# A change to a kernel

A Trainium2 kernel in Tile for eight cores. Each change is traced through the code before it is run; then its result is given, and at the end why.

## The inputs

From the reference program:

~~~python
kernel_name = 'mk_xattn_ffn_d1_seqx_r4_b64dce'
~~~

The reference program's inputs, by name, type and shape, before any split over the cores:

~~~text
x: bfloat16 [8, 512, 256]
ctx_1024: bfloat16 [8, 512, 256]
L0_xattn_Wq: bfloat16 [256, 256]
L0_xattn_bq: bfloat16 [256]
L0_xattn_Wk: bfloat16 [256, 256]
L0_xattn_bk: bfloat16 [256]
L0_xattn_Wv: bfloat16 [256, 256]
L0_xattn_bv: bfloat16 [256]
L0_xattn_Wo: bfloat16 [256, 256]
L0_xattn_bo: bfloat16 [256]
L0_ffn_W1: bfloat16 [8, 1024, 256]
L0_ffn_b1: bfloat16 [8, 1024]
L0_ffn_W2: bfloat16 [8, 256, 1024]
L0_ffn_b2: bfloat16 [8, 256]
~~~

## The kernel

This version passes the check below. Lines that stand in the diff are not repeated here, as marked.

~~~python
from concourse import bass, mybir
# ... lines 2 to 15 stand in the diff
        "x": (cores, None, None),
        "ctx_1024": (cores, None, None),
        "L0_ffn_W1": (cores, None, None),
        "L0_ffn_b1": (cores, None),
# ... lines 20 to 28 stand in the diff
    x_d, ctx_d = ins["x"], ins["ctx_1024"]
# ... lines 30 to 35 stand in the diff
        tc.psum_pool(name="ps", bufs=1) as ps,
# ... lines 37 to 46 stand in the diff
        wqn = sb.tile([128, 2, D], BF, name="wqn")
        wkn = sb.tile([128, 2, D], BF, name="wkn")
# ... lines 49 to 134 stand in the diff
            nc.vector.bn_aggr(mv1[:, c, :], st[:])
# ... lines 136 to 195 stand in the diff
                        start=True, stop=True,
# ... lines 197 to 327 stand in the diff
                rank = arm.logical % 8
                if rank == 0:
                    total = 0
                    for r in range(1, 8):
                        base = (arm.logical % 128) + r
                        total += get_cc_xor_peer_info(base, r, node_id_4=arm.node_id_4).peer_dma_mask.bit_count()
                    nc.sync.dma_start(out=outv[c, :, 0, :], in_=osb[c][:])
                    if c == 0:
                        cc.wait_entry_barrier(synchronizes=[r[:] for r in recv])
# ... lines 337 to 384 stand in the diff
~~~

## The check

Each version is built for the chip and then run in the instruction-level simulator with its race detector on. The run must end, and the outputs must be finite and agree with the reference within bounds. A version can fail by a data race, a semaphore race, a deadlock, NaN or inf, wrong values, a read of memory that it has not written, or a refusal by the build. The simulator fills memory that was never written with NaN and refuses most reads of bytes that still belong to an earlier tile. Tile gives a tile its slot at its first write; tiles of one tag take their slots in the order in which the code first writes them, while other ready work may be reordered; a deadlock over slots is found when the kernel is built.

## Change 1, to the kernel above

~~~diff
--- before.py
+++ after.py
@@ -2,14 +2,18 @@
 from concourse.replica_groups import get_cc_xor_peer_info
 BF = mybir.dt.bfloat16
 F32 = mybir.dt.float32
+I32 = mybir.dt.int32
 ACTF = mybir.ActivationFunctionType
 ALU = mybir.AluOpType
+AX = mybir.AxisListType
 ET = mybir.EngineType
 NH, HD, S, D, DI = 16, 16, 512, 256, 1024
 KT = 4
 NC = 4
-GU = 3
 LN_EPS = 1e-5
+HP = HD + 1
+SAFE_SQ = (4.0 * 60.0) ** 2
+IF_SLOT = 11
 def input_shard_spec():
     cores = ("core_a", "core_b", "hbm")
     return {
@@ -20,9 +24,14 @@
         "L0_ffn_W2": (cores, None, None),
         "L0_ffn_b2": (cores, None),
     }
-def _route_to_rank0(arm):
-    rank = arm.logical % 8
-    return get_cc_xor_peer_info(arm.logical % 128, rank, node_id_4=arm.node_id_4)
+def _unit_groups():
+    groups, u, k = [], 0, 0
+    while u < NC * NH:
+        n = min((2, 3)[k % 2], NC * NH - u)
+        groups.append(list(range(u, u + n)))
+        u += n
+        k += 1
+    return groups
 def kernel(tc, ins, outs):
     nc = tc.nc
     out = outs[0]
@@ -30,6 +39,7 @@
     wq_d, wk_d, wv_d, wo_d = (ins["L0_xattn_W" + k] for k in "qkvo")
     bq_d, bk_d, bv_d, bo_d = (ins["L0_xattn_b" + k] for k in "qkvo")
     w1_d, b1_d, w2_d, b2_d = (ins["L0_ffn_" + k] for k in ("W1", "b1", "W2", "b2"))
+    PE, ACT, DVE, POOL, SP = ET.PE, ET.Activation, ET.DVE, ET.Pool, ET.SP
     with (
         tc.sbuf_pool(name="sb", bufs=1) as sb,
         tc.sbuf_pool(name="wk", bufs=2) as wk,
@@ -37,10 +47,14 @@
     ):
         recv = [sb.tile([128, 7, D], BF, name=f"recv{c}") for c in range(NC)]
         osb = [sb.tile([128, D], BF, name=f"osb{c}") for c in range(NC)]
-        sc = [ps.tile([128, 3, 512], F32, name=f"sc{k}") for k in range(2)]
+        scb = [ps.tile([128, 512], F32, name=f"scb{k}") for k in range(0)]
+        scB = ps.tile([128, 2, 512], F32, name="scB")
+        scA = ps.tile([128, 3, 512], F32, name="scA")
+        sc = [scB, scA]
         pv = ps.tile([128, 512], F32, name="pv")
-        misc = ps.tile([128, 512], F32, name="misc")
-        def bank_bf(t):
+        m0 = ps.tile([128, 512], F32, name="m0")
+        m1 = ps.tile([128, 512], F32, name="m1")
+        def bf(t):
             return t.bitcast(BF)
         ctxn = sb.tile([128, KT, D], BF, name="ctxn")
         xn_nat = sb.tile([128, NC, D], BF, name="xn_nat")
@@ -49,86 +63,70 @@
         wvn = sb.tile([128, 2, D], BF, name="wvn")
         won = sb.tile([128, 2, D], BF, name="won")
         w1n = sb.tile([128, 8, D], BF, name="w1n")
+        w1c = sb.tile([128, 8, D], BF, name="w1c")
         w2n = sb.tile([128, 2, DI], BF, name="w2n")
-        qb_row = sb.tile([1, NH, 32], BF, name="qb_row")
-        kb_row = sb.tile([1, NH, 32], BF, name="kb_row")
-        brow = sb.tile([1, 3, D], BF, name="brow")
-        b1n = sb.tile([8, 128], BF, name="b1n")
-        nc.sync.dma_start(out=ctxn[:], in_=ctx_d[0].rearrange("(p t) d -> p t d", t=KT))
-        nc.scalar.dma_start(out=wkn[:], in_=wk_d[:, :].rearrange("(o p) d -> p o d", p=128))
-        nc.sync.dma_start(out=xn_nat[:], in_=x_d[0].rearrange("(p t) d -> p t d", t=NC))
-        nc.scalar.dma_start(out=wqn[:], in_=wq_d[:, :].rearrange("(o p) d -> p o d", p=128))
-        nc.sync.dma_start(out=wvn[:], in_=wv_d[:, :].rearrange("(o p) d -> p o d", p=128))
+        brow = sb.tile([22, 128], BF, name="brow")
         ident = sb.tile([128, 128], BF, name="ident")
         zer = sb.tile([128, 512], BF, name="zer")
-        ones = sb.tile([128, 128], BF, name="ones")
-        onesrow = sb.tile([1, 512], BF, name="onesrow")
+        wkT = sb.tile([128, 2, NH, 32], BF, name="wkT")
+        wqT = sb.tile([128, 2, NH, 32], BF, name="wqT")
+        v_aug = sb.tile([128, KT, NH, HP], BF, name="v_aug")
+        nhalf = sb.tile([128, NC], F32, name="nhalf")
+        blk = sb.tile([128, 4], BF, name="blk")
+        xv = x_d[0].rearrange("(p t) d -> p t d", t=NC)
+        w3 = lambda w: w[:, :].rearrange("(o p) d -> p o d", p=128)
+        nc.sync.dma_start(out=xn_nat[:, 0, :], in_=xv[:, 0, :])
+        nc.scalar.dma_start(out=ctxn[:], in_=ctx_d[0].rearrange("(p t) d -> p t d", t=KT))
+        nc.sync.dma_start(out=wkn[:], in_=w3(wk_d))
         nc.vector.memset(zer[:], 0.0)
-        nc.gpsimd.memset(qb_row[:], 0.0)
-        nc.gpsimd.memset(kb_row[:], 0.0)
-        nc.gpsimd.memset(kb_row[:, :, HD : HD + 1], 1.0)
-        nc.vector.memset(onesrow[:], 1.0)
-        nc.gpsimd.dma_start(out=kb_row[:, :, 0:HD], in_=bk_d[:].rearrange("(a h d) -> a h d", a=1, d=HD))
-        nc.gpsimd.dma_start(out=qb_row[:, :, 0:HD], in_=bq_d[:].rearrange("(a h d) -> a h d", a=1, d=HD))
+        nc.gpsimd.memset(brow[:], 0.0)
+        browp = brow[:].rearrange("r (j e) -> r j e", e=32)
+        nc.gpsimd.memset(browp[0:4, :, HD : HD + 1], 1.0)
         nc.gpsimd.memset(ident[:], 0.0)
         nc.gpsimd.affine_select(
             out=ident[:], in_=ident[:], compare_op=ALU.not_equal, fill=1.0, base=0,
             pattern=[[-1, 128]], channel_multiplier=1,
         )
-        wkT = sb.tile([128, 2, NH, 32], BF, name="wkT")
-        wqT = sb.tile([128, 2, NH, 32], BF, name="wqT")
-        nc.vector.memset(wkT[:], 0.0)
-        nc.vector.memset(wqT[:], 0.0)
-        nc.gpsimd.dma_start(out=brow[:, 0, :], in_=bv_d[:].rearrange("(a d) -> a d", a=1))
-        nc.gpsimd.dma_start(out=brow[:, 1, :], in_=bo_d[:].rearrange("(a d) -> a d", a=1))
-        nc.gpsimd.dma_start(out=brow[:, 2, :], in_=b2_d[0:1, :])
-        nc.gpsimd.dma_start(out=b1n[:], in_=b1_d[0].rearrange("(k p) -> k p", p=128))
-        nc.sync.dma_start(out=won[:], in_=wo_d[:, :].rearrange("(o p) d -> p o d", p=128))
+        nc.sync.dma_start(out=wqn[:], in_=w3(wq_d))
+        nc.scalar.dma_start(out=browp[0:4, :, 0:HD], in_=bk_d[:].rearrange("(g j d) -> g j d", j=4, d=HD))
+        nc.sync.dma_start(out=browp[4:8, :, 0:HD], in_=bq_d[:].rearrange("(g j d) -> g j d", j=4, d=HD))
+        nc.vector.memset(wkT[:, 0, :, :], 0.0)
+        nc.vector.memset(wkT[:, 1, :, :], 0.0)
+        nc.vector.memset(wqT[:, 0, :, :], 0.0)
+        nc.vector.memset(wqT[:, 1, :, :], 0.0)
+        nc.gpsimd.memset(nhalf[:], -0.5)
+        nc.sync.dma_start(out=wvn[:], in_=w3(wv_d))
+        nc.gpsimd.dma_start(out=xn_nat[:, 1:NC, :], in_=xv[:, 1:NC, :])
+        nc.sync.dma_start(out=brow[8:10, :], in_=bv_d[:].rearrange("(k p) -> k p", p=128))
+        nc.sync.dma_start(out=brow[10:12, :], in_=bo_d[:].rearrange("(k p) -> k p", p=128))
+        nc.sync.dma_start(out=brow[12:14, :], in_=b2_d[0].rearrange("(k p) -> k p", p=128))
+        nc.sync.dma_start(out=brow[14:22, :], in_=b1_d[0].rearrange("(k p) -> k p", p=128))
         nc.sync.dma_start(out=w2n[:], in_=w2_d[0].rearrange("(o p) d -> p o d", p=128))
+        nc.sync.dma_start(out=won[:], in_=w3(wo_d))
         nc.sync.dma_start(out=w1n[:], in_=w1_d[0].rearrange("(k p) d -> p k d", p=128))
-        v_aug = sb.tile([128, KT, NH, HD + 1], BF, name="v_aug")
-        nc.gpsimd.memset(v_aug[:], 1.0)
-        negmean = sb.tile([128, 128], BF, name="negmean")
-        nc.gpsimd.memset(negmean[:], -1.0 / D)
-        nc.gpsimd.memset(ones[:], 1.0)
-        def transpose_w(dst, wn):
-            for kb in range(2):
-                for o in range(2):
-                    nc.tensor.transpose(
-                        dst[:, kb * 256 + o * 128 : kb * 256 + (o + 1) * 128],
-                        wn[:, o, kb * 128 : (kb + 1) * 128], ident[:],
-                    )
         ctxT = sb.tile([128, 2, S], BF, name="ctxT")
-        ctxT_ps = bank_bf(sc[0][:, 0, :])
-        for kb in range(2):
-            for t in range(KT):
-                nc.tensor.transpose(
-                    ctxT_ps[:, kb * 512 + t * 128 : kb * 512 + (t + 1) * 128],
-                    ctxn[:, t, kb * 128 : (kb + 1) * 128], ident[:],
-                )
-        wkT_ps = bank_bf(sc[0][:, 1, :])[:, 0:512]
-        transpose_w(wkT_ps, wkn)
-        nc.scalar.copy(ctxT[:, 0, :], ctxT_ps[:, 0:512])
-        nc.vector.tensor_copy(
-            wkT[:, :, :, 0:HD], wkT_ps.rearrange("p (k h d) -> p k h d", k=2, d=HD)
-        )
-        nc.scalar.copy(ctxT[:, 1, :], ctxT_ps[:, 512:1024])
-        bcol_ps = misc[:, 0:8]
-        for k, row in enumerate((kb_row, qb_row)):
-            for g in range(4):
-                nc.tensor.matmul(
-                    bcol_ps[:, k * 4 + g : k * 4 + g + 1],
-                    row[:, 4 * g : 4 * g + 4, :].rearrange("a h d -> a (h d)"),
-                    onesrow[:, 0:1], start=True, stop=True,
-                )
-        bcol = sb.tile([128, 8], F32, name="bcol")
-        nc.vector.tensor_copy(bcol[:], bcol_ps)
+        qT = sb.tile([128, NC, 4, 128], BF, name="qT")
+        kT = sb.tile([128, 4, S], BF, name="kT")
+        bcol = sb.tile([128, 22], F32, name="bcol")
+        bcolb = sb.tile([128, 22], BF, name="bcolb")
+        mv1 = sb.tile([128, NC, 2], F32, name="mv1")
         ve1 = sb.tile([128, NC], F32, name="ve1")
-        nhalf = sb.tile([128, NC], F32, name="nhalf")
-        nc.gpsimd.memset(nhalf[:], -0.5)
-        mv1 = sb.tile([128, NC, 2], F32, name="mv1")
         rs1 = sb.tile([128, NC], F32, name="rs1")
         xln = sb.tile([128, NC, D], BF, name="xln")
+        xT = sb.tile([128, NC, 2, 128], BF, name="xT")
+        xbT = sb.tile([128, NC, 2, 128], BF, name="xbT")
+        wvT = sb.tile([128, 2, D], BF, name="wvT")
+        w2T = sb.tile([128, 8, D], BF, name="w2T")
+        wg = sb.tile([128, 2, 512], BF, name="wg")
+        ri = sb.tile([128, 2, 512], BF, name="ri")
+        bop = sb.tile([128, 2], F32, name="bop")
+        beffb = sb.tile([128, 2, 128], BF, name="beffb")
+        beff = sb.tile([128, D], F32, name="beff")
+        ksq = sb.tile([128, 4, S], BF, name="ksq")
+        qsq = sb.tile([128, NC, 4, 128], BF, name="qsq")
+        def tr(dst, src):
+            p = src.shape[0]
+            nc.tensor.transpose(dst, src, ident[0:p, 0:p])
         def ln1_stats(c):
             st = wk.tile([128, 6], F32, name="st1")
             nc.vector.bn_stats(st[:], xn_nat[:, c, :])
@@ -136,60 +134,47 @@
         def ln1_rstd(c0, c1):
             nc.vector.tensor_scalar(ve1[:, c0:c1], mv1[:, c0:c1, 1], LN_EPS, None, op0=ALU.add)
             nc.gpsimd.tensor_tensor(rs1[:, c0:c1], ve1[:, c0:c1], nhalf[:, c0:c1], op=ALU.pow)
-        def ln1_apply(c):
-            nc.vector.tensor_scalar(
+        def ln1_apply(c, eng):
+            eng.tensor_scalar(
                 xln[:, c, :], xn_nat[:, c, :], mv1[:, c, 0:1], rs1[:, c : c + 1],
                 op0=ALU.subtract, op1=ALU.mult,
             )
-        qT = sb.tile([128, NC, 4, 128], BF, name="qT")
-        kT = sb.tile([128, 4, S], BF, name="kT")
-        def q_project(c, tbank, pbank):
-            xT_ps = bank_bf(tbank)[:, 0:256]
-            for kb in range(2):
-                nc.tensor.transpose(
-                    xT_ps[:, kb * 128 : (kb + 1) * 128], xln[:, c, kb * 128 : (kb + 1) * 128], ident[:]
-                )
-            xT = wk.tile([128, 2, 128], BF, name="xT")
-            nc.vector.tensor_copy(xT[:], xT_ps.rearrange("p (k t) -> p k t", k=2))
-            for g in range(4):
-                for kb in range(2):
-                    nc.tensor.matmul(
-                        pbank[:, g * 128 : (g + 1) * 128],
-                        wqT[:, kb, 4 * g : 4 * g + 4, :].rearrange("p h d -> p (h d)"),
-                        xT[:, kb, :], start=kb == 0, stop=kb == 1,
-                    )
-            nc.vector.tensor_tensor(
-                qT[:, c, :, :], pbank.rearrange("p (g t) -> p g t", g=4),
-                bcol[:, 4:8].unsqueeze(2).to_broadcast([128, 4, 128]), op=ALU.add,
-            )
-        def k_project(g, pbank, eng):
+        def k_project(g, bank, act=False):
             for kb in range(2):
                 nc.tensor.matmul(
-                    pbank, wkT[:, kb, 4 * g : 4 * g + 4, :].rearrange("p h d -> p (h d)"),
+                    bank, wkT[:, kb, 4 * g : 4 * g + 4, :].rearrange("p h d -> p (h d)"),
                     ctxT[:, kb, :], start=kb == 0, stop=kb == 1,
                 )
-            if eng == "act":
-                nc.scalar.activation(kT[:, g, :], pbank, ACTF.Identity, bias=bcol[:, g : g + 1])
+            if act:
+                nc.scalar.activation(kT[:, g, :], bank, ACTF.Identity, bias=bcol[:, g : g + 1])
             else:
-                nc.vector.tensor_scalar(kT[:, g, :], pbank, bcol[:, g : g + 1], None, op0=ALU.add)
-        ln1_stats(0)
-        ln1_rstd(0, 1)
-        ln1_apply(0)
-        wqT_ps = bank_bf(sc[0][:, 2, :])[:, 0:512]
-        transpose_w(wqT_ps, wqn)
-        nc.scalar.copy(wqT[:, :, :, 0:HD], wqT_ps.rearrange("p (k h d) -> p k h d", k=2, d=HD))
-        k_project(0, sc[1][:, 0, :], "act")
-        q_project(0, pv[:], sc[1][:, 1, :])
-        n_units = NC * NH
-        groups = [list(range(i, min(i + GU, n_units))) for i in range(0, n_units, GU)]
+                nc.vector.tensor_scalar(kT[:, g, :], bank, bcol[:, g : g + 1], None, op0=ALU.add)
+        def q_mms(c, g, bank):
+            for kb in range(2):
+                nc.tensor.matmul(
+                    bank[:, g * 128 : (g + 1) * 128],
+                    wqT[:, kb, 4 * g : 4 * g + 4, :].rearrange("p h d -> p (h d)"),
+                    xT[:, c, kb, :], start=kb == 0, stop=kb == 1,
+                )
+        def q_evac(c, g0, g1, bank):
+            nc.vector.tensor_tensor(
+                qT[:, c, g0:g1, :], bank[:, g0 * 128 : g1 * 128].rearrange("p (g t) -> p g t", t=128),
+                bcol[:, 4 + g0 : 4 + g1].unsqueeze(2).to_broadcast([128, g1 - g0, 128]), op=ALU.add,
+            )
+        def q_project(c, bank):
+            for g in range(4):
+                q_mms(c, g, bank)
+            q_evac(c, 0, 4, bank)
+        groups = _unit_groups()
         NG = len(groups)
-        ex = {}
+        exr = [sb.tile([128, 3, 512], BF, name=f"ex{k}") for k in range(6)]
+        ex = [exr[i % 6] for i in range(NG)]
         def scores(i):
             for kt in range(KT):
                 for s, u in enumerate(groups[i]):
                     c, h = divmod(u, NH)
                     g, j = divmod(h, 4)
-                    r = slice(32 * j, 32 * j + HD + 1)
+                    r = slice(32 * j, 32 * j + HP)
                     nc.tensor.matmul(
                         sc[i % 2][:, s, kt * 128 : (kt + 1) * 128],
                         kT[r, g, kt * 128 : (kt + 1) * 128], qT[r, c, g, :],
@@ -197,131 +182,66 @@
                     )
         def expo(i):
             n = len(groups[i])
-            ex[i] = wk.tile([128, GU, 512], BF, name="ex", bufs=3)
             nc.scalar.activation(ex[i][:, 0:n, :], sc[i % 2][:, 0:n, :], ACTF.Exp, scale=0.25)
-        def pvmm(i, after_chunk):
-            for s, u in enumerate(groups[i]):
-                c, h = divmod(u, NH)
-                for kt in range(KT):
-                    nc.tensor.matmul(
-                        pv[:, h * (HD + 1) : (h + 1) * (HD + 1)],
-                        ex[i][:, s, kt * 128 : (kt + 1) * 128], v_aug[:, kt, h, :],
-                        start=kt == 0, stop=kt == KT - 1,
-                    )
-                if h == NH - 1:
-                    after_chunk(c)
-        wvT = sb.tile([128, 2, D], BF, name="wvT")
-        def v_setup():
-            wvT_ps = bank_bf(misc[:])[:, 0:512]
-            transpose_w(wvT_ps, wvn)
-            nc.vector.tensor_copy(wvT[:], wvT_ps.rearrange("p (k d) -> p k d", k=2))
-            for half, bank in enumerate((pv, misc)):
-                for t2 in range(2):
-                    t = half * 2 + t2
-                    o = bank[:, t2 * 256 : (t2 + 1) * 256]
-                    for kb in range(2):
-                        nc.tensor.matmul(
-                            o, ctxT[:, kb, t * 128 : (t + 1) * 128], wvT[:, kb, :],
-                            start=kb == 0, stop=False,
-                        )
-                    nc.tensor.matmul(o, onesrow[:, 0:128], brow[:, 0, :], start=False, stop=True)
-                nc.vector.tensor_copy(
-                    v_aug[:, half * 2 : half * 2 + 2, :, 0:HD],
-                    bank[:].rearrange("p (t h d) -> p t h d", t=2, d=HD),
+        group_of = {u: (i, s) for i, gr in enumerate(groups) for s, u in enumerate(gr)}
+        cn = [sb.tile([128, NH, HD], BF, name=f"cn{c}") for c in range(NC)]
+        pvv = pv[:, 0 : NH * HP].rearrange("p (h d) -> p h d", d=HP)
+        def pv_unit(u):
+            c, h = divmod(u, NH)
+            i, s = group_of[u]
+            for kt in range(KT):
+                nc.tensor.matmul(
+                    pv[:, h * HP : (h + 1) * HP],
+                    ex[i][:, s, kt * 128 : (kt + 1) * 128], v_aug[:, kt, h, :],
+                    start=kt == 0, stop=kt == KT - 1,
                 )
-        woT = sb.tile([128, 2, D], BF, name="woT")
-        w2T = sb.tile([128, 8, D], BF, name="w2T")
-        weff = sb.tile([128, 2, D], BF, name="weff")
-        wcT = sb.tile([128, 2, D], BF, name="wcT")
-        b1c = sb.tile([128, 8], BF, name="b1c")
-        beff_row = sb.tile([1, D], BF, name="beff_row")
-        beff = sb.tile([128, D], F32, name="beff")
-        xb = sb.tile([128, NC, D], F32, name="xb")
-        def wo_setup():
-            woT_ps = bank_bf(misc[:])[:, 0:512]
-            transpose_w(woT_ps, won)
-            nc.vector.tensor_copy(woT[:], woT_ps.rearrange("p (k d) -> p k d", k=2))
-            nc.tensor.matmul(misc[:, 0:256], onesrow[:, 0:128], brow[:, 1, :], start=True, stop=True)
-            for c in range(NC):
-                nc.vector.tensor_tensor(xb[:, c, :], misc[:, 0:256], xn_nat[:, c, :], op=ALU.add)
-        def w2_transpose(kh):
-            ps_ = bank_bf(misc[:])
-            for k in range(4):
-                for o in range(2):
-                    kk = kh * 4 + k
-                    nc.tensor.transpose(
-                        ps_[:, k * 256 + o * 128 : k * 256 + (o + 1) * 128],
-                        w2n[:, o, kk * 128 : (kk + 1) * 128], ident[:],
-                    )
-            for k2 in range(2):
-                nc.vector.tensor_copy(
-                    w2T[:, kh * 4 + 2 * k2 : kh * 4 + 2 * k2 + 2, :],
-                    ps_[:, k2 * 512 : (k2 + 1) * 512].rearrange("p (k d) -> p k d", k=2),
-                )
-        def weff_setup():
-            for ib in range(2):
-                for k in range(8):
-                    nc.tensor.matmul(
-                        misc[:, ib * 256 : (ib + 1) * 256], w1n[:, k, ib * 128 : (ib + 1) * 128],
-                        w2T[:, k, :], start=k == 0, stop=k == 7,
-                    )
-            nc.vector.tensor_copy(weff[:], misc[:].rearrange("p (k d) -> p k d", k=2))
-            for k in range(2):
-                nc.tensor.matmul(misc[:, 0:256], negmean[:], weff[:, k, :], start=k == 0, stop=k == 1)
+        def norm(c, h0, h1):
+            rc = wk.tile([128, NH], F32, name="rc")
+            nc.vector.reciprocal(rc[:, h0:h1], pvv[:, h0:h1, HD])
             nc.vector.tensor_tensor(
-                wcT[:], weff[:], misc[:, 0:256].unsqueeze(1).to_broadcast([128, 2, D]), op=ALU.add
-            )
-        def beff_setup():
-            b1_ps = bank_bf(misc[:])[:, 0:8]
-            nc.tensor.transpose(b1_ps, b1n[:], ident[0:8, 0:8])
-            nc.vector.tensor_copy(b1c[:], b1_ps)
-            for k in range(8):
-                nc.tensor.matmul(
-                    misc[0:1, 0:256], b1c[:, k : k + 1], w2T[:, k, :], start=k == 0, stop=False
-                )
-            nc.tensor.matmul(misc[0:1, 0:256], onesrow[:, 0:1], brow[:, 2, :], start=False, stop=True)
-            nc.vector.tensor_copy(beff_row[:], misc[0:1, 0:256])
-            nc.tensor.matmul(misc[:, 0:256], onesrow[:, 0:128], beff_row[:], start=True, stop=True)
-            nc.vector.tensor_copy(beff[:], misc[:, 0:256])
-        def tail(c, banks):
-            b0, b1, b2, b3 = banks
-            rc = wk.tile([128, NH], F32, name="rc")
-            pvv = pv[:, 0 : NH * (HD + 1)].rearrange("p (h d) -> p h d", d=HD + 1)
-            nc.vector.reciprocal(rc[:], pvv[:, :, HD])
-            cn = wk.tile([128, NH, HD], BF, name="cn")
-            nc.vector.tensor_tensor(
-                cn[:], pvv[:, :, 0:HD], rc[:].unsqueeze(2).to_broadcast([128, NH, HD]), op=ALU.mult
-            )
-            cnf = cn[:].rearrange("p h d -> p (h d)")
-            cT_ps = bank_bf(b0)[:, 0:256]
-            for kb in range(2):
-                nc.tensor.transpose(cT_ps[:, kb * 128 : (kb + 1) * 128], cnf[:, kb * 128 : (kb + 1) * 128], ident[:])
-            cT = wk.tile([128, 2, 128], BF, name="cT")
-            nc.vector.tensor_copy(cT[:], cT_ps.rearrange("p (k t) -> p k t", k=2))
-            for kb in range(2):
-                nc.tensor.matmul(b1[:, 0:256], cT[:, kb, :], woT[:, kb, :], start=kb == 0, stop=kb == 1)
-            x2 = wk.tile([128, D], BF, name="x2")
-            nc.vector.tensor_tensor(x2[:], b1[:, 0:256], xb[:, c, :], op=ALU.add)
-            zT_ps = bank_bf(b2)[:, 0:256]
-            for kb in range(2):
-                nc.tensor.transpose(zT_ps[:, kb * 128 : (kb + 1) * 128], x2[:, kb * 128 : (kb + 1) * 128], ident[:])
-            st = wk.tile([128, 6], F32, name="st2")
-            mv = wk.tile([128, 2], F32, name="mv2")
-            nc.vector.bn_stats(st[:], x2[:])
-            nc.vector.bn_aggr(mv[:], st[:])
-            rs = wk.tile([128, 1], F32, name="rs2")
-            ve = wk.tile([128, 1], F32, name="ve2")
-            nc.vector.tensor_scalar(ve[:], mv[:, 1:2], LN_EPS, None, op0=ALU.add)
-            nc.gpsimd.tensor_tensor(rs[:], ve[:], nhalf[:, 0:1], op=ALU.pow)
-            zT = wk.tile([128, 2, 128], BF, name="zT")
-            nc.vector.tensor_copy(zT[:], zT_ps.rearrange("p (k t) -> p k t", k=2))
-            x2b = wk.tile([128, D], F32, name="x2b")
-            nc.gpsimd.tensor_tensor(x2b[:], x2[:], beff[:], op=ALU.add)
-            for kb in range(2):
-                nc.tensor.matmul(b3[:, 0:256], zT[:, kb, :], wcT[:, kb, :], start=kb == 0, stop=kb == 1)
-            nc.vector.scalar_tensor_tensor(
-                osb[c][:], b3[:, 0:256], rs[:, 0:1], x2b[:], op0=ALU.mult, op1=ALU.add
-            )
+                cn[c][:, h0:h1, :], pvv[:, h0:h1, 0:HD],
+                rc[:, h0:h1].unsqueeze(2).to_broadcast([128, h1 - h0, HD]), op=ALU.mult,
+            )
+        def warm(n, bank):
+            for _ in range(n):
+                nc.tensor.matmul(bank, zer[:, 0:128], zer[:], start=True, stop=True)
+        man = tc.manual_schedule(engines={PE, ACT, DVE})
+        man.__enter__()
+        warm(5, scB[:, 0, :])
+        ln1_stats(0)
+        ln1_rstd(0, 1)
+        ct = [bf(scA[:, 0, :])[:, 0:512], bf(scA[:, 1, :])[:, 0:512]]
+        for kb in range(2):
+            for t in range(KT):
+                tr(ct[kb][:, t * 128 : (t + 1) * 128], ctxn[:, t, kb * 128 : (kb + 1) * 128])
+            if kb == 0:
+                nc.scalar.copy(ctxT[:, 0, :], ct[0])
+        ln1_apply(0, nc.vector)
+        nc.scalar.copy(ctxT[:, 1, :], ct[1])
+        def w_tr(dst, wn, o):
+            for kb in range(2):
+                tr(dst[:, kb * 128 : (kb + 1) * 128], wn[:, o, kb * 128 : (kb + 1) * 128])
+        def w_evac(dst, o, src):
+            nc.vector.tensor_copy(
+                dst[:, :, 8 * o : 8 * o + 8, 0:HD], src.rearrange("p (k h d) -> p k h d", k=2, d=HD)
+            )
+        wk_ps, wq_ps = bf(scA[:, 2, :]), bf(m0[:])
+        w_tr(wk_ps[:, 0:256], wkn, 0)
+        w_evac(wkT, 0, wk_ps[:, 0:256])
+        xt_ps = bf(m1[:])
+        for kb in range(2):
+            tr(xt_ps[:, kb * 128 : (kb + 1) * 128], xln[:, 0, kb * 128 : (kb + 1) * 128])
+        nc.vector.tensor_copy(xT[:, 0, :, :], xt_ps[:, 0:256].rearrange("p (k t) -> p k t", k=2))
+        b_ps = bf(pv[:])[:, 0:22]
+        tr(b_ps, brow[:])
+        nc.scalar.copy(bcol[:], b_ps)
+        w_tr(wq_ps[:, 0:256], wqn, 0)
+        w_evac(wqT, 0, wq_ps[:, 0:256])
+        k_project(0, scB[:, 0, :], act=True)
+        q_mms(0, 0, m1[:])
+        q_mms(0, 1, m1[:])
+        q_evac(0, 0, 2, m1[:])
+        k_project(1, scB[:, 1, :], act=True)
         outv = out[:, :, :].rearrange("b (p t) d -> t p b d", t=NC)
         def gather(cc, c):
             for arm in tc.SwitchCoreId([ET.Pool, ET.SP]):
@@ -337,48 +257,313 @@
                     cc.wait_inc(cc.sems[c], total, acquire=[recv[c][:]])
                     nc.sync.dma_start(out=outv[c, :, 1:8, :], in_=recv[c][:])
                 else:
-                    peer = _route_to_rank0(arm)
+                    peer = get_cc_xor_peer_info(arm.logical % 128, rank, node_id_4=arm.node_id_4)
                     cc.remote_dma(
                         recv[c][:, rank - 1, :], osb[c][:], remote_sem=cc.sems[c],
                         pid=peer.peer_pid, routing_id=peer.peer_routing_id,
                         dma_engine_mask=peer.peer_dma_mask,
                     )
+        def j_wq1(b):
+            p = bf(b[:])
+            w_tr(p[:, 0:256], wqn, 1)
+            w_tr(p[:, 256:512], wkn, 1)
+            w_evac(wkT, 1, p[:, 256:512])
+            w_evac(wqT, 1, p[:, 0:256])
+        def j_wv(b):
+            p = bf(b[:])
+            for kb in range(2):
+                for o in range(2):
+                    tr(p[:, kb * 256 + o * 128 : kb * 256 + (o + 1) * 128], wvn[:, o, kb * 128 : (kb + 1) * 128])
+            nc.vector.tensor_copy(wvT[:], p[:, 0:512].rearrange("p (k d) -> p k d", k=2))
+        def j_v(half):
+            def f(b):
+                for t2 in range(2):
+                    t = half * 2 + t2
+                    for kb in range(2):
+                        nc.tensor.matmul(
+                            b[:, t2 * 256 : (t2 + 1) * 256], ctxT[:, kb, t * 128 : (t + 1) * 128], wvT[:, kb, :],
+                            start=kb == 0, stop=kb == 1,
+                        )
+                nc.vector.tensor_copy(
+                    v_aug[:, half * 2 : half * 2 + 2, :, 0:HD],
+                    b[:].rearrange("p (t h d) -> p t h d", t=2, d=HD),
+                )
+            return f
+        def j_k(g):
+            return lambda b: k_project(g, b[:])
+        def j_q0(b):
+            q_mms(0, 2, b[:])
+            q_mms(0, 3, b[:])
+            q_evac(0, 2, 4, b[:])
+        def j_ln(b):
+            for c in range(1, NC):
+                ln1_stats(c)
+            ln1_rstd(1, NC)
+            for c in range(1, NC):
+                ln1_apply(c, nc.gpsimd)
+        def j_xt(b):
+            p = bf(b[:])
+            for c in range(1, NC):
+                for kb in range(2):
+                    tr(p[:, ((c - 1) * 2 + kb) * 128 : ((c - 1) * 2 + kb + 1) * 128],
+                       xln[:, c, kb * 128 : (kb + 1) * 128])
+            nc.vector.tensor_copy(
+                xT[:, 1:NC, :, :], p[:, 0:768].rearrange("p (c k t) -> p c k t", c=3, k=2)
+            )
+        def j_q(c):
+            return lambda b: q_project(c, b[:])
+        def j_w2(kh):
+            def f(b):
+                p = bf(b[:])
+                for k in range(4):
+                    for o in range(2):
+                        kk = kh * 4 + k
+                        tr(p[:, k * 256 + o * 128 : k * 256 + (o + 1) * 128], w2n[:, o, kk * 128 : (kk + 1) * 128])
+                for k2 in range(2):
+                    nc.vector.tensor_copy(
+                        w2T[:, kh * 4 + 2 * k2 : kh * 4 + 2 * k2 + 2, :],
+                        p[:, k2 * 512 : (k2 + 1) * 512].rearrange("p (k d) -> p k d", k=2),
+                    )
+            return f
+        def j_weff(ib, kh):
+            def f(b):
+                for k in range(4 * kh, 4 * kh + 4):
+                    nc.tensor.matmul(
+                        b[:, ib * 256 : (ib + 1) * 256], w1c[:, k, ib * 128 : (ib + 1) * 128],
+                        w2T[:, k, :], start=k == 0, stop=k == 7,
+                    )
+                if ib == 1 and kh == 1:
+                    nc.vector.tensor_copy(ri[:, :, 256:512], b[:].rearrange("p (k d) -> p k d", k=2))
+            return f
+        def j_wo(b):
+            p = bf(b[:])
+            for kb in range(2):
+                for o in range(2):
+                    tr(p[:, kb * 256 + o * 128 : kb * 256 + (o + 1) * 128], won[:, o, kb * 128 : (kb + 1) * 128])
+            nc.vector.tensor_copy(wg[:, :, 0:256], p[:, 0:512].rearrange("p (k d) -> p k d", k=2))
+        def j_g(b):
+            for ib in range(2):
+                for mk in range(2):
+                    nc.tensor.matmul(
+                        b[:, ib * 256 : (ib + 1) * 256], won[:, mk, ib * 128 : (ib + 1) * 128],
+                        ri[:, mk, 256:512], start=mk == 0, stop=mk == 1,
+                    )
+            nc.vector.tensor_copy(wg[:, :, 256:512], b[:].rearrange("p (k d) -> p k d", k=2))
+        def j_bias(b):
+            for o in range(2):
+                for kb in range(2):
+                    nc.tensor.matmul(
+                        b[:, o : o + 1], wg[:, kb, o * 128 : (o + 1) * 128], bcolb[:, 8 + kb : 9 + kb],
+                        start=kb == 0, stop=kb == 1,
+                    )
+            for o in range(2):
+                for k in range(8):
+                    nc.tensor.matmul(
+                        b[:, 2 + o : 3 + o], w2T[:, k, o * 128 : (o + 1) * 128], bcolb[:, 14 + k : 15 + k],
+                        start=k == 0, stop=k == 7,
+                    )
+            nc.vector.tensor_tensor(bop[:], b[:, 0:2], bcol[:, 10:12], op=ALU.add)
+            bc = wk.tile([128, 2], F32, name="bc")
+            nc.vector.tensor_tensor(bc[:], b[:, 2:4], bcol[:, 12:14], op=ALU.add)
+            nc.vector.tensor_copy(beffb[:], bc[:].unsqueeze(2).to_broadcast([128, 2, 128]))
+        def j_beff(b):
+            for o in range(2):
+                nc.tensor.matmul(b[:, o * 128 : (o + 1) * 128], beffb[:, o, :], ident[:], start=True, stop=True)
+            nc.vector.tensor_copy(beff[:], b[:, 0:256])
+        def j_xbt(b):
+            p = bf(b[:])
+            for kb in range(2):
+                for c in range(NC):
+                    tr(p[:, (kb * NC + c) * 128 : (kb * NC + c + 1) * 128], xn_nat[:, c, kb * 128 : (kb + 1) * 128])
+            for kb in range(2):
+                nc.vector.tensor_scalar(
+                    xbT[:, :, kb, :], p[:, kb * 512 : (kb + 1) * 512].rearrange("p (c t) -> p c t", c=NC),
+                    bop[:, kb : kb + 1], None, op0=ALU.add,
+                )
+        def j_w1c(b):
+            mu = wk.tile([128, 8], F32, name="mu")
+            nc.vector.tensor_reduce(mu[:], w1n[:], axis=AX.X, op=ALU.add)
+            nc.vector.tensor_scalar(mu[:], mu[:], 1.0 / D, None, op0=ALU.mult)
+            nc.gpsimd.tensor_tensor(
+                w1c[:], w1n[:], mu[:].unsqueeze(2).to_broadcast([128, 8, D]), op=ALU.subtract
+            )
+        flag = sb.tile([1, 1], I32, name="flag")
+        nm = sb.tile([128, 2], BF, name="nm")
+        def j_sq(b):
+            nc.gpsimd.tensor_tensor(ksq[:], kT[:], kT[:], op=ALU.mult)
+            nc.gpsimd.tensor_tensor(qsq[:], qT[:], qT[:], op=ALU.mult)
+        def j_n1(b):
+            for g in range(4):
+                for t in range(KT):
+                    nc.tensor.matmul(
+                        b[:, (g * 4 + t) * 4 : (g * 4 + t) * 4 + 4], ksq[:, g, t * 128 : (t + 1) * 128], blk[:],
+                        start=True, stop=True,
+                    )
+                    nc.tensor.matmul(
+                        b[:, 64 + (g * 4 + t) * 4 : 64 + (g * 4 + t) * 4 + 4], qsq[:, t, g, :], blk[:],
+                        start=True, stop=True,
+                    )
+            nc.vector.tensor_reduce(
+                nm[:], b[:, 0:128].rearrange("p (a n) -> p a n", a=2), axis=AX.X, op=ALU.max
+            )
+        def j_n2(b):
+            p = bf(b[:])
+            for a in range(2):
+                tr(p[0:1, a * 128 : (a + 1) * 128], nm[:, a : a + 1])
+            n2 = wk.tile([1, 2], F32, name="n2")
+            nc.vector.tensor_reduce(
+                n2[:], p[0:1, 0:256].rearrange("p (a n) -> p a n", a=2), axis=AX.X, op=ALU.max
+            )
+            nc.vector.tensor_scalar(
+                flag[:], n2[:, 0:1], n2[:, 1:2], SAFE_SQ, op0=ALU.mult, op1=ALU.is_gt
+            )
+        def t_tr(c, kb, b):
+            tr(bf(b[:])[:, kb * 128 : (kb + 1) * 128],
+               cn[c][:, 8 * kb : 8 * kb + 8, :].rearrange("p h d -> p (h d)"))
+        cT = [sb.tile([128, 2, 128], BF, name=f"cT{c}") for c in range(NC)]
+        def j_t1(c):
+            def f(b):
+                for kb in range(2):
+                    t_tr(c, kb, b)
+                nc.vector.tensor_copy(cT[c][:], bf(b[:])[:, 0:256].rearrange("p (k t) -> p k t", k=2))
+            return f
+        def t_x(c, b):
+            for kb in range(2):
+                nc.tensor.matmul(b[:], xbT[:, c, kb, :], ri[:, kb, :], start=kb == 0, stop=False)
+        def t_c(c, kb, b):
+            nc.tensor.matmul(b[:], cT[c][:, kb, :], wg[:, kb, :], start=False, stop=kb == 1)
+        def t_out(c, b):
+            st = wk.tile([128, 6], F32, name="st2")
+            mv = wk.tile([128, 2], F32, name="mv2")
+            rs = wk.tile([128, 1], F32, name="rs2")
+            ve = wk.tile([128, 1], F32, name="ve2")
+            x2b = wk.tile([128, D], F32, name="x2b")
+            nc.vector.bn_stats(st[:], b[:, 0:256])
+            nc.vector.bn_aggr(mv[:], st[:])
+            nc.vector.tensor_scalar(ve[:], mv[:, 1:2], LN_EPS, None, op0=ALU.add)
+            nc.gpsimd.tensor_tensor(rs[:], ve[:], nhalf[:, 0:1], op=ALU.pow)
+            nc.vector.tensor_tensor(x2b[:], b[:, 0:256], beff[:], op=ALU.add)
+            nc.vector.scalar_tensor_tensor(
+                osb[c][:], b[:, 256:512], rs[:, 0:1], x2b[:], op0=ALU.mult, op1=ALU.add
+            )
+        def j_t2(c, cc):
+            def f(b):
+                t_x(c, b)
+                for kb in range(2):
+                    t_c(c, kb, b)
+                t_out(c, b)
+                gather(cc, c)
+            return f
+        def row_max_shift():
+            nmx = wk.tile([128, NH], F32, name="nmx")
+            neg = sb.tile([128, NH, 32], BF, name="neg")
+            nc.vector.memset(neg[:], 0.0)
+            for c in range(NC):
+                for h in range(NH):
+                    g, j = divmod(h, 4)
+                    r = slice(32 * j, 32 * j + HD)
+                    bank = scA[:, h % 3, :]
+                    nc.tensor.matmul(bank, qT[r, c, g, :], kT[r, g, :], start=True, stop=True)
+                    nc.vector.tensor_reduce(nmx[:, h : h + 1], bank, axis=AX.X, op=ALU.max)
+                nc.vector.tensor_scalar(neg[:, :, HD], nmx[:], -1.0, None, op0=ALU.mult)
+                p = bf(scB[:, 0, :])
+                for g in range(4):
+                    tr(p[:, g * 128 : (g + 1) * 128], neg[:, 4 * g : 4 * g + 4, :].rearrange("p h d -> p (h d)"))
+                nc.vector.tensor_tensor(
+                    qT[:, c, :, :], qT[:, c, :, :], p[:, 0:512].rearrange("p (g t) -> p g t", g=4), op=ALU.add
+                )
         with tc.collective(
             replica_groups=[list(range(8))], shared_outs=[r[:] for r in recv], sems=NC
         ) as cc:
+            nc.gpsimd.memset(v_aug[:], 1.0)
+            nc.gpsimd.memset(blk[:], 0.0)
+            for j in range(4):
+                nc.gpsimd.memset(blk[32 * j : 32 * j + HD, j : j + 1], 1.0)
+            nc.gpsimd.memset(ri[:, :, 0:256], 0.0)
+            for kb in range(2):
+                nc.gpsimd.tensor_copy(ri[:, kb, kb * 128 : (kb + 1) * 128], ident[:])
+            jobs = {
+                0: [j_wq1],
+                1: [j_k(2), j_q0],
+                2: [j_wv, j_k(3), j_ln],
+                3: [j_xt, j_v(0)],
+                4: [j_q(1), j_v(1)],
+                5: [j_w1c],
+                6: [j_q(2)],
+                7: [j_q(3), j_sq],
+                8: [j_w2(0)],
+                9: [j_n1],
+                10: [j_n2],
+                11: [j_w2(1)],
+                12: [j_weff(0, 0)],
+                13: [j_weff(0, 1)],
+                14: [j_weff(1, 0)],
+                15: [j_weff(1, 1), j_wo],
+                16: [j_g, j_bias],
+                17: [j_beff, j_xbt],
+                18: [j_t1(0), j_t2(0, cc)],
+                20: [j_t1(1), j_t2(1, cc)],
+                22: [j_t1(2), j_t2(2, cc)],
+            }
+            bank_of = {j_weff: m0}
+            nc.vector.tensor_copy(bcolb[:], bcol[:])
+            done = {"u": 0}
+            def pv_step(limit, most):
+                n = 0
+                while done["u"] < limit and n < most:
+                    u = done["u"]
+                    if u % NH == 0 and u > 0 and n > 0:
+                        break
+                    pv_unit(u)
+                    n += 1
+                    done["u"] += 1
+                    if u % NH == NH - 1 and u < NC * NH - 1:
+                        norm(u // NH, 0, NH)
+                        break
+            def upto(i):
+                return groups[i][0] if i < NG else NC * NH
             scores(0)
-            k_project(1, sc[1][:, 2, :], "dve")
-            v_setup()
-            expo(0)
-            k_project(2, misc[:], "dve")
-            scores(1)
-            k_project(3, misc[:], "dve")
-            def after_chunk(c):
-                if c + 2 < NC:
-                    q_project(c + 2, misc[:], misc[:])
-                if c < NC - 1:
-                    tail(c, (misc[:], misc[:], misc[:], misc[:]))
-                else:
-                    tail(c, (sc[0][:, 0, :], sc[0][:, 1, :], sc[0][:, 2, :], sc[1][:, 0, :]))
-                gather(cc, c)
-            for i in range(NG):
-                if i > 0:
-                    expo(i)
-                if i + 2 < NG:
-                    scores(i + 2)
-                pvmm(i, after_chunk)
-                if i == 0:
-                    for c in range(1, NC):
-                        ln1_stats(c)
-                    ln1_rstd(1, NC)
-                    for c in range(1, NC):
-                        ln1_apply(c)
-                    q_project(1, misc[:], misc[:])
-                if i == 1:
-                    wo_setup()
-                if i == 2:
-                    w2_transpose(0)
-                    w2_transpose(1)
-                if i == 3:
-                    weff_setup()
-                    beff_setup()
+            turn = 0
+            for i in range(NG - 1):
+                if i == IF_SLOT:
+                    v = nc.values_load(flag[0:1, 0:1], engines=[PE, ACT, DVE], min_val=0, max_val=1)
+                    with tc.If(v > 0):
+                        row_max_shift()
+                        keep = done["u"]
+                        done["u"] = 0
+                        scores(0)
+                        for k in range(i):
+                            expo(k)
+                            scores(k + 1)
+                            pv_step(min(upto(k + 1), keep), 100)
+                            pv_step(min(upto(k + 1), keep), 100)
+                        assert done["u"] == keep
+                expo(i)
+                scores(i + 1)
+                if i >= 5:
+                    pv_step(upto(i), 6)
+                for job in jobs.get(i, ()):
+                    b = (m0, m1)[turn % 2]
+                    turn += 1
+                    if 12 <= i <= 15:
+                        b = m1 if job is j_wo else m0
+                    job(b)
+            L = NC - 1
+            expo(NG - 1)
+            while done["u"] < upto(NG - 1):
+                pv_step(upto(NG - 1), 100)
+            norm(L, 0, 8)
+            t_tr(L, 0, m0)
+            nc.vector.tensor_copy(cT[L][:, 0, :], bf(m0[:])[:, 0:128])
+            t_x(L, m1)
+            t_c(L, 0, m1)
+            lasth = upto(NG - 1) % NH
+            norm(L, 8, lasth)
+            pv_step(NC * NH, 100)
+            norm(L, lasth, NH)
+            tr(bf(scB[:, 0, :])[:, 0:128], cn[L][:, 8:NH, :].rearrange("p h d -> p (h d)"))
+            nc.vector.tensor_copy(cT[L][:, 1, :], bf(scB[:, 0, :])[:, 0:128])
+            t_c(L, 1, m1)
+            t_out(L, m1)
+            gather(cc, L)
+        man.__exit__(None, None, None)
~~~

### Trace

1. Inventory, in diff order.
- Header: `HP` = 17, `SAFE_SQ` = 57600, `IF_SLOT` = 11. `_unit_groups` alternates sizes 2 and 3.
- PSUM: `scB` has 2 banks, `scA` 3, and `pv`, `m0`, `m1` one each. `scb` is an empty list.
- Loads: `brow` [22,128] replaces the bias rows, and `xn_nat` is split in two DMAs.
- Setup: weights are transposed in halves under `manual_schedule` on PE, ACT and DVE.
- `ex`: six persistent buffers used as a ring.
- Jobs table: setup work is spread over slots, with `m0` and `m1` alternating.
- Algebra: bv is folded into `bop`, W1 is centred into `w1c`, and `wg` and `ri` are 512 wide.
- Guard: `flag`, `values_load`, `tc.If` and a replay.
- Tail: the last chunk is normalised in three pieces.

2. PSUM space. 2+3+1+1+1 = 8 banks, exactly the 16 KiB per partition. SBUF growth is a few tens of KiB (`ex` is 6×3072 B, `ksq` and `qsq` 4096 B each), with `recv` at 14336 B in total. The printed tiles stay far below about 208 KiB.

3. Groups. Group 2m starts at unit 5m and group 2m+1 at 5m+2. Groups 0 to 23 cover 60 units, group 24 has 60,61, and group 25 has `min(3, 2)` = 2: 62,63. So NG = 26. Even groups have 2 units and use `sc[0]` = `scB`; odd groups have at most 3 and use `scA`. Every `s` is in range.

4. Does the `ex` ring overwrite values not yet consumed? `expo(i)` reuses the buffer of group i-6.
- i=5: `pv_step(upto(5)=12, 6)` does units 0-5.
- i=6: ex[0] held units 0,1, which are done. Units 6-11 follow.
- i=7: ex[1] held 2-4, done. Units 12-15 follow, then `norm(0)` and a break.
- i=8: ex[2] held 5,6, done. Units 16-19 follow, limit 20.
- i=9 reaches 22, i=10 reaches 25, i=13 reaches 32 with `norm(1)`.
- i=20: from 47, unit 47 is done, `norm(2)` runs, done = 48. i=21 reaches 52 and i=24 reaches 60.
- `expo(25)` reuses group 19 (47-49), done by i=21.
No live buffer is lost.

5. Are the inputs of `scores(i+1)` ready? `scores(1)` covers heads 2-4, needing g0 and g1; `k_project(1...)` and `q_mms(0, 1, m1[:])` precede it. `scores(3)` at i=2 needs g2, from `j_k(2), j_q0` in slot 1. `scores(5)` at i=4 needs g3, from slot 2. `scores(6)` at i=5 holds unit 16; `j_xt` is slot 3 and `j_q(1)` slot 4. Chunk 2 begins in group 13 and `j_q(2)` is slot 6. Values: `j_v(0)` and `j_v(1)` are slots 3 and 4, and the first PV is slot 5. `wkT` heads 8-15 come from `j_wq1` in slot 0, before `j_k(2)`.

6. Bias tile. `brow` is memset over all 22 rows; rows 0:4 then get 1.0 at column HD, rows 4:8 keep 0. The DMAs cover 0:4, 4:8, 8:10, 10:12, 12:14 and 14:22, so b1 is 8×128. `tr(b_ps, brow[:])` uses `ident[0:22, 0:22]`; 22 is even, so the 2-byte transpose pairs stay aligned. k row 16 is 1 and q row 16 is 0, so scores get no offset. The zeroed weight padding leaves rows 17-31 finite for `ksq`.

7. Setup banks. `ct` uses scA 0 and 1, `wk_ps` scA 2, `wq_ps` m0, `xt_ps` m1, `b_ps` pv. `q_mms(0,0,m1)` follows the `xT` copy out of m1. ACT copies bank 0 and PE fills bank 1; those are different banks, and same-bank pairs carry data dependences.

8. Could a split accumulation be broken? `j_weff(0,0)` starts m0 in slot 12 and `(0,1)` ends it in 13; `(1,0)` starts in 14 and `(1,1)` ends in 15. The Trainium skill's PSUM page says a start clears only bits of the bank, not data, so columns 0:256 survive. Nothing else uses m0 there: `b = m1 if job is j_wo else m0`. In the last tail m1 is opened by `t_x(L, m1)`; the intervening writes go to m0, pv and scB. `j_bias` groups finish one after another.

9. Algebra. `w1c` subtracts each W1 row's mean over 256 inputs, so x @ `ri[:, :, 256:512]` equals the centred product. `j_g` contracts `won` rows with `ri`, giving woT·Weff. Then `b` holds x2 | x2·Weff from `t_x` plus `t_c`. Normalised probabilities sum to 1, so Wo·bv + bo in `bop` is exact apart from rounding. `beffb` against `ident` broadcasts W2·b1 + b2 across rows. Extra bf16 rounding of G is small relative error.

10. Readiness of these: `w2T` slots 8 and 11, `w1c` slot 5, `ri` slot 15 before `j_g` in 16, woT slot 15, `bop` 16, `xbT` and `beff` 17, first `j_t2` 18. `cn[0]` is normalised in slot 7, `cn[1]` in 13 (read in 20), `cn[2]` in 20 (read in 22).

11. Operand legality. Pool ops (`w1c`, `ksq`, `qsq`, `xln`, `pow`) touch SBUF only. `t_out` has one PSUM input per DVE op: b with `beff`, b with `x2b`. `nm` is a bf16 reduce output, but with `ALU.max`, not a sum; the sum `mu` is F32. Whether the builder objects to a bf16 max is not shown, though nothing is accumulated. `blk` memsets start at 0, 32, 64 and 96.

12. Guard. `flag` is written by DVE in slot 10 and loaded in 11 for PE, ACT and DVE; the If body uses exactly those engines. `keep` = 25. Replay k=10 has `min(27, 25)`, and the two calls per k cover the break at unit 15, so the assert at build holds. The replay ends with `scores(11)` and ex groups 5-10, the state the main line expects. On the untaken path the scores remain. If untaken, |q||k| ≤ 240 gives exponents up to 60, about 1e26, finite in bf16 and F32.

13. Does replay clash with Pool's read of `qT`? `qsq` feeds `j_n1`, hence `flag`, so that read has completed. Nesting `tc.If` in a manual schedule and an open collective is builder behaviour the Trainium skill does not describe.

14. Last chunk. `lasth` = 62 % 16 = 14. `norm(L,0,8)`, `norm(L,8,14)`, units 62 and 63, `norm(L,14,16)`: together all 16 heads. Each norm reads only the `rc` columns it wrote. scB bank 0 was drained by `expo(24)`.

15. Collective. `gather` is called for 0, 1, 2, 3 once each, with the same semaphores, increments and recv rows. Senders need nothing from rank 0 beyond the unchanged entry protocol. Pool's `pow` for chunk c+1 may sit behind a gather, but peers reach their sends independently, so no cycle forms.

16. Weighing. No traced line gives a wrong read, overwritten buffer or cycle. The riskiest access is the reuse of `ex[i % 6]`, closed by `pv_step(upto(i), 6)` and the counts of step 4. Residual risk lies in the conditional inside the manual schedule. The forecast is a pass.

Verdict before the run: it passes the check (chance of passing: 77 in 100).

### Result

The version passed the check.

## Why change 1 passed

A near version read memory that it had not written, or went out of bounds:

~~~text
concourse.bass_interp.WorkerFailure: Worker process crashed during simulation: 1 (exit code 1), 2 (exit code 1), 3 (exit code 1), 4 (exit code 1), 5 (exit code 1), 6 (exit code 1), 7 (exit code 1), 8 (exit code 1)
Worker 1 raised RuntimeError: Attempt to read data for sbuf tensor qT_161 (id: 32) accessed memory that's uninitialized
(The other workers' errors are in this exception's `raised`, and on stderr.)
~~~

From that version to this one:

~~~diff
--- before.py
+++ after.py
@@ -168,5 +168,6 @@
         groups = _unit_groups()
         NG = len(groups)
-        ex = {}
+        exr = [sb.tile([128, 3, 512], BF, name=f"ex{k}") for k in range(6)]
+        ex = [exr[i % 6] for i in range(NG)]
         def scores(i):
             for kt in range(KT):
@@ -182,5 +183,4 @@
         def expo(i):
             n = len(groups[i])
-            ex[i] = wk.tile([128, 3, 512], BF, name="ex", bufs=6)
             nc.scalar.activation(ex[i][:, 0:n, :], sc[i % 2][:, 0:n, :], ACTF.Exp, scale=0.25)
         group_of = {u: (i, s) for i, gr in enumerate(groups) for s, u in enumerate(gr)}
@@ -487,7 +487,7 @@
                 1: [j_k(2), j_q0],
                 2: [j_wv, j_k(3), j_ln],
-                3: [j_v(0), j_v(1)],
-                4: [j_xt],
-                5: [j_q(1), j_w1c],
+                3: [j_xt, j_v(0)],
+                4: [j_q(1), j_v(1)],
+                5: [j_w1c],
                 6: [j_q(2)],
                 7: [j_q(3), j_sq],
@@ -541,5 +541,5 @@
                 expo(i)
                 scores(i + 1)
-                if i >= 4:
+                if i >= 5:
                     pv_step(upto(i), 6)
                 for job in jobs.get(i, ()):
~~~

The fragile place is the order of trips. In trip `i` the code issues `scores(i + 1)` before `for job in jobs.get(i, ())`. Group 6 is units 15 and 16, and unit 16 is chunk 1, head 0, so `scores(6)`, issued in trip 5, reads `qT[r, c, g, :]` with c = 1. Here `4: [j_q(1), j_v(1)]` writes that chunk in trip 4, from the `xT` that `3: [j_xt, j_v(0)]` made in trip 3.

The near version had `4: [j_xt]` and `5: [j_q(1), j_w1c]`. Its `scores(6)` therefore stood ahead of the first write of chunk 1 in the code. A read traced before any write has no producer to wait for, and the message names `qT_161` as uninitialized. It does not print the reading instruction; by the code's order `scores(6)` is the first read of chunk 1, and the parts of chunk 0 read before it were already written.

Moving the projection pushed `j_v(1)` from trip 3 to trip 4. Since `pv_step` runs before the jobs of its trip, `if i >= 5:` keeps the first PV behind that write. With the old `if i >= 4:` it would have read `v_aug` still holding the memset's 1.0 for the second half (not run).

The deciding rule comes from the code's order and the message: a producer in `jobs` must be written in a trip before the one whose `scores(i + 1)` reads it.

On a chip. No chip run of this version is shown, and a pass in the simulator leaves that open.

The trace in hindsight. The forecast was right. Step 5 decided it: unit 16 in `scores(6)` at i=5, with `j_q(1)` in slot 4, and values in slots 3 and 4 before the first PV in slot 5. The recounts of groups, ring, replay and norms in steps 3, 4, 12 and 14 hold.

Step 8 has one false detail: "the intervening writes go to m0, pv and scB". After `t_x(L, m1)` only pv and scB are written; `t_tr(L, 0, m0)` comes before it.

The pass settles for the build that the `tc.If` inside the manual schedule and collective is accepted, and the bf16 `ALU.max` output too. Those doubts in steps 11 and 13 rested on builder behaviour. Whether the run took the If branch is not shown.

To carry over. When setup jobs are spread over the trips of a software-pipelined loop, find for each produced chunk the first trip whose lookahead call reads it, counting groups that straddle a chunk boundary, and check that the producer is written before that call.
